# A change to a kernel

A Trainium2 kernel in Tile for eight cores. Each change is traced through the code before it is run; then its result is given, and at the end why.

## The inputs

From the reference program:

~~~python
kernel_name = 'mk_vit_tower_cls_d1_tok_img1024_r4_911b40'
~~~

The reference program's inputs, by name, type and shape, before any split over the cores:

~~~text
x: bfloat16 [32, 3, 256, 256]
cls_tok: bfloat16 [1, 1, 256]
L0_tok_scharr: bfloat16 [2, 1, 3, 3]
L0_attn_W1: bfloat16 [256, 1024]
L0_attn_b1: bfloat16 [1024]
L0_attn_W2: bfloat16 [256, 256]
L0_attn_b2: bfloat16 [256]
L0_attn_gamma: bfloat16 [256]
L0_attn_beta: bfloat16 [256]
L0_ffn_r1_w: bfloat16 [128, 262]
L0_ffn_r1_b: bfloat16 [128]
L0_ffn_r2_w: bfloat16 [32, 128]
L0_ffn_w_up: bfloat16 [32, 1024, 256]
L0_ffn_w_down: bfloat16 [32, 256, 512]
L0_ffn_a_up: bfloat16 [16, 256, 256]
L0_ffn_a_down: bfloat16 [16, 256, 128]
~~~

## The kernel

This version passes the check below. Parts that the changes do not touch are left out, as marked.

~~~python
import contextlib
from concourse import mybir
import concourse.bass as bass
F32 = mybir.dt.float32
F16 = mybir.dt.float16
BF = mybir.dt.bfloat16
I32 = mybir.dt.int32
A = mybir.ActivationFunctionType
O = mybir.AluOpType
X = mybir.AxisListType.X
SHARD = ("core_a", "core_b", "hbm")
ALL = [list(range(8))]
S = 257
# ... lines 14 to 22 left out
def kernel(tc, ins, outs):
    nc = tc.nc
    out = outs[0]
    V, P_, AC, T = nc.vector, nc.gpsimd, nc.scalar, nc.tensor
    xall = nc.dram_tensor("xall", [8, 9, 128, 256], BF)
    yall = nc.dram_tensor("yall", [8, 4, 3, 128, 256], BF)
    ev = nc.dram_tensor("ev", [8, 128, 9, 256], BF)
    idxd = nc.dram_tensor("idxd", [4, 336], I32)
    with (
# ... lines 32 to 38 stand in the diff
        nc.scalar.dma_start(out=vraw[0:8, :], in_=ins["L0_attn_b1"][:].rearrange("(a p) -> a p", p=128))
        nc.scalar.dma_start(out=vraw[8:10, :], in_=ins["L0_attn_gamma"][:].rearrange("(a p) -> a p", p=128))
        nc.scalar.dma_start(out=vraw[10:12, :], in_=ins["L0_attn_beta"][:].rearrange("(a p) -> a p", p=128))
        nc.scalar.dma_start(out=vraw[12:13, :], in_=ins["L0_ffn_r1_b"][:].rearrange("(a p) -> a p", p=128))
        kraw = C.tile([128, 18], BF, name="kraw")
        nc.scalar.dma_start(out=kraw[:], in_=ins["L0_tok_scharr"][:].rearrange("a b c d -> (a b c d)").partition_broadcast(128))
        clsb = C.tile([128, 256], BF, name="clsb")
        nc.scalar.dma_start(out=clsb[:], in_=ins["cls_tok"][:].rearrange("a b c -> (a b c)").partition_broadcast(128))
        w1 = C.tile([128, 2, 1024], BF, name="w1")
        xt = []
        for b in range(4):
            t = FA.tile([128, 3, 2, 256], BF, name=f"xt{b}")
            xt.append(t)
        nc.sync.dma_start(out=xt[0][:], in_=ins["x"][0].rearrange("c (p t) w -> p c t w", t=2))
        nc.sync.dma_start(out=w1[:], in_=ins["L0_attn_W1"][:].rearrange("(a p) n -> p a n", p=128))
        b1v = C.tile([1, 256], BF, name="b1v")
        nc.scalar.dma_start(out=b1v[:], in_=ins["L0_attn_b1"][256:512].unsqueeze(0))
        for b in range(1, 4):
            nc.sync.dma_start(out=xt[b][:], in_=ins["x"][b].rearrange("c (p t) w -> p c t w", t=2))
        w2b = C.tile([128, 2, 256], BF, name="w2b")
        nc.scalar.dma_start(out=w2b[:], in_=ins["L0_attn_W2"][:].rearrange("(a p) n -> p a n", p=128))
        b2b = C.tile([128, 256], BF, name="b2b")
        nc.scalar.dma_start(out=b2b[:], in_=ins["L0_attn_b2"][:].partition_broadcast(128))
        r1b = C.tile([128, 262], BF, name="r1b")
        nc.scalar.dma_start(out=r1b[:], in_=ins["L0_ffn_r1_w"][:])
        r2b = C.tile([32, 128], BF, name="r2b")
        nc.scalar.dma_start(out=r2b[:], in_=ins["L0_ffn_r2_w"][:])
        wur = B.tile([128, 4, 8, 256], BF, name="wur")
        wdr = B.tile([128, 4, 2, 512], BF, name="wdr")
        aur = B.tile([128, 2, 2, 256], BF, name="aur")
        adr = B.tile([128, 2, 2, 128], BF, name="adr")
        for e in range(4):
            nc.sync.dma_start(out=wur[:, e], in_=ins["L0_ffn_w_up"][e].rearrange("(a p) c -> p a c", p=128))
            nc.sync.dma_start(out=wdr[:, e], in_=ins["L0_ffn_w_down"][e].rearrange("(a p) c -> p a c", p=128))
        for g in range(2):
            nc.sync.dma_start(out=aur[:, g], in_=ins["L0_ffn_a_up"][g].rearrange("(a p) c -> p a c", p=128))
            nc.sync.dma_start(out=adr[:, g], in_=ins["L0_ffn_a_down"][g].rearrange("(a p) c -> p a c", p=128))
        ones = C.tile([128, 256], F32, name="ones")
        V.memset(ones[:], 1.0)
        id32 = C.tile([128, 128], F32, name="id32")
        P_.affine_select(out=id32[:], in_=ones[:, :128], pattern=[[1, 128]], compare_op=O.is_equal, fill=0.0, base=0, channel_multiplier=-1)
        id16 = C.tile([128, 128], F16, name="id16")
        V.tensor_copy(out=id16[:], in_=id32[:])
        idb = C.tile([128, 128], BF, name="idb")
        V.tensor_copy(out=idb[:], in_=id32[:])
        sup = C.tile([128, 128], F32, name="sup")
# ... lines 85 to 90 stand in the diff
        def kv(ky):
            return kb[:, :, ky, :].unsqueeze(3).to_broadcast([128, 2, 3, 128])
        def ev_(m):
            return m[:].unsqueeze(1).unsqueeze(1).to_broadcast([128, 2, 3, 128])
        Mee = C.tile([128, 2, 3, 128], BF, name="Mee")
        V.tensor_tensor(out=Mee[:], in0=ev_(id32), in1=kv(1), op=O.mult)
        Moe = C.tile([128, 2, 3, 128], BF, name="Moe")
        Meo = C.tile([128, 2, 3, 128], BF, name="Meo")
        tb1 = W.tile([128, 2, 3, 128], F32, name="tb1", bufs=1)
        tb2 = W.tile([128, 2, 3, 128], F32, name="tb2", bufs=1)
        P_.tensor_tensor(out=tb1[:], in0=ev_(sup), in1=kv(0), op=O.mult)
        P_.tensor_tensor(out=tb2[:], in0=ev_(id32), in1=kv(2), op=O.mult)
        V.tensor_tensor(out=Moe[:], in0=tb1[:], in1=tb2[:], op=O.add)
        tb1 = W.tile([128, 2, 3, 128], F32, name="tb1", bufs=1)
        tb2 = W.tile([128, 2, 3, 128], F32, name="tb2", bufs=1)
        V.tensor_tensor(out=tb1[:], in0=ev_(sdn), in1=kv(2), op=O.mult)
        V.tensor_tensor(out=tb2[:], in0=ev_(id32), in1=kv(0), op=O.mult)
        V.tensor_tensor(out=Meo[:], in0=tb1[:], in1=tb2[:], op=O.add)
        bands = {(0, 0): Mee, (1, 1): Mee, (1, 0): Moe, (0, 1): Meo}
        halfn = C.tile([128, 16], F32, name="halfn")
        P_.memset(halfn[:], -0.5)
        halfp = C.tile([128, 16], F32, name="halfp")
        P_.memset(halfp[:], 0.5)
        tiny = C.tile([128, 1], F32, name="tiny")
        P_.memset(tiny[:], 1e-6)
        onesr = C.tile([1, 128], BF, name="onesr")
        P_.memset(onesr[:], 1.0)
        mk = C.tile([128, 2, 16], F32, name="mk")
        o216 = ones[:, :32].rearrange("p (a b) -> p a b", a=2)
        P_.affine_select(out=mk[:], in_=o216, pattern=[[128, 2], [-16, 16]], compare_op=O.is_ge, fill=0.0, base=0, channel_multiplier=1)
        P_.affine_select(out=mk[:], in_=mk[:], pattern=[[-128, 2], [16, 16]], compare_op=O.is_ge, fill=0.0, base=15, channel_multiplier=-1)
        mkr = C.tile([16, 256], F32, name="mkr")
        P_.affine_select(out=mkr[:], in_=ones[:16, :], pattern=[[1, 256]], compare_op=O.is_ge, fill=0.0, base=0, channel_multiplier=-16)
        P_.affine_select(out=mkr[:], in_=mkr[:], pattern=[[-1, 256]], compare_op=O.is_ge, fill=0.0, base=15, channel_multiplier=16)
        pe = C.tile([128, 2], F32, name="pe")
        V.tensor_reduce(out=pe[:], in_=mk[:, 0, :].rearrange("p (a e) -> p e a", e=2)[:, :, 0:4], axis=X, op=O.add)
        gh = FA.tile([128, 4, 2, 258], BF, name="gh")
        gl = FA.tile([128, 4, 2, 258], BF, name="gl")
        for t in (gh, gl):
            P_.memset(t[:, :, :, 0:1], 0.0)
            P_.memset(t[:, :, :, 257:258], 0.0)
        vp = [C.tile([128, 2, 512], F16, name=f"vp{i}") for i in range(2)]
        for t in vp:
            P_.memset(t[:], 0.0)
        h0 = FA.tile([128, 9, 256], F32, name="h0")
        h2 = B.tile([128, 9, 256], F32, name="h2")
# ... lines 137 to 153 stand in the diff
            T.transpose(pt[:, :13], v32[:], id32[:13, :13])
            cols = C.tile([128, 13], F32, name="cols")
            V.tensor_copy(out=cols[:], in_=pt[:, :13])
            w2f = W.tile([128, 2, 256], F32, name="w2f", bufs=1)
            V.tensor_copy(out=w2f[:], in_=w2b[:])
            gw = W.tile([128, 2, 256], F32, name="gw", bufs=1)
            for a in range(2):
                V.tensor_scalar(out=gw[:, a, :], in0=w2f[:, a, :], scalar1=cols[:, 8 + a:9 + a], scalar2=None, op0=O.mult)
            m256 = C.tile([128, 128], F32, name="m256")
            V.memset(m256[:], 1.0 / 256)
            pt = pg([128, 256])
            for a in range(2):
                T.matmul(pt[:], m256[:], gw[:, a, :], start=(a == 0), stop=(a == 1))
            Wy = C.tile([128, 2, 257], F16, name="Wy")
            Wl = C.tile([128, 2, 256], F16, name="Wl")
            for a in range(2):
                V.tensor_tensor(out=gw[:, a, :], in0=gw[:, a, :], in1=pt[:], op=O.subtract)
                V.tensor_copy(out=Wy[:, a, :256], in_=gw[:, a, :])
                V.tensor_tensor(out=Wl[:, a, :], in0=gw[:, a, :], in1=Wy[:, a, :256], op=O.subtract)
            P_.memset(Wy[:, :, 256:257], 1.0 / 256)
            cinv = C.tile([128, 1], BF, name="cinv")
            P_.memset(cinv[:], 1.0 / 256)
            btr = W.tile([128, 2, 128], F32, name="btr")
            for a in range(2):
                V.tensor_scalar(out=btr[:, a, :], in0=ones[:, :128], scalar1=cols[:, 10 + a:11 + a], scalar2=None, op0=O.mult)
            pt = pg([128, 256])
            for a in range(2):
                T.matmul(pt[:], btr[:, a, :], w2f[:, a, :], start=(a == 0), stop=(a == 1))
            bW = C.tile([128, 256], F32, name="bW")
            V.tensor_tensor(out=bW[:], in0=pt[:], in1=b2b[:], op=O.add)
            def ln_stats(src, mv):
                st = W.tile([128, 6], F32, name="st")
                V.bn_stats(out=st[:], in_=src)
                V.bn_aggr(out=mv, in_=st[:])
            def rsq(dst, src, n, eps, np_=128):
                ve = W.tile([128, 4], F32, name="ve")
                V.tensor_scalar(out=ve[:np_, :n], in0=src, scalar1=eps, scalar2=None, op0=O.add)
                P_.tensor_tensor(out=dst, in0=ve[:np_, :n], in1=halfn[:np_, :n], op=O.pow)
            V.tensor_copy(out=h0[:, 8, :], in_=clsb[:])
# ... lines 193 to 195 left out
            rsq(crs[:], cmv[:, 1:2], 1, 1e-5)
            xnc = C.tile([128, 256], F16, name="xnc")
            V.tensor_scalar(out=xnc[:], in0=h0[:, 8, :], scalar1=cmv[:, 0:1], scalar2=crs[:, 0:1], op0=O.subtract, op1=O.mult)
            xcT = C.tile([128, 2, 16], F16, name="xcT")
            pt = pg([128, 2, 128], F16)
            for a in range(2):
                T.transpose(pt[:, a, :], xnc[:, a * 128:(a + 1) * 128], id16[:])
            V.tensor_copy(out=xcT[:], in_=pt[:, :, :16])
            pt = pg([128, 8])
            for t in range(8):
                for a in range(2):
                    T.matmul(pt[:, t:t + 1], w1[:, a, t * 128:(t + 1) * 128], xcT[:, a, 0:1], start=(a == 0), stop=(a == 1))
            pre = C.tile([128, 8], F32, name="pre")
            V.tensor_tensor(out=pre[:], in0=pt[:], in1=cols[:, 0:8], op=O.add)
            pc = C.tile([128, 8], F32, name="pc")
            AC.activation(out=pc[:], in_=pre[:], func=A.Silu)
            kcb = C.tile([128, 2, 16], F16, name="kcb")
            qcb = C.tile([128, 2, 16], F16, name="qcb")
            for a in range(2):
                V.tensor_scalar(out=qcb[:, a, :], in0=mk[:, a, :], scalar1=pc[:, 4 + a:5 + a], scalar2=None, op0=O.mult)
                V.tensor_scalar(out=kcb[:, a, :], in0=mk[:, a, :], scalar1=pc[:, 6 + a:7 + a], scalar2=None, op0=O.mult)
            pt = pg([128, 128])
# ... lines 218 to 221 left out
            V.tensor_tensor(out=qk[:], in0=pc[:, 4:6], in1=pc[:, 6:8], op=O.mult)
            pt = pg([128, 2])
            T.matmul(pt[:], bo[:], qk[:], start=True, stop=True)
            scc = C.tile([128, 2], F32, name="scc")
            AC.activation(out=scc[:], in_=pt[:], func=A.Silu)
            avcc = C.tile([128, 2], F32, name="avcc")
            V.tensor_tensor(out=avcc[:], in0=scc[:], in1=pc[:, 2:4], op=O.mult)
            pt = pg([16, 256])
            for a in range(2):
                T.matmul(pt[:], xcT[:, a, :], w1[:, a, 256:512], start=(a == 0), stop=False)
            T.matmul(pt[:], onesr[:, :16], b1v[:], start=False, stop=True)
            vcr = C.tile([16, 256], F32, name="vcr")
# ... lines 234 to 401 stand in the diff
            t0 = W.tile([128, 1], F32, name="t0")
            V.tensor_scalar(out=t0[:], in0=r1f[:, 260:261], scalar1=16.0, scalar2=None, op0=O.mult)
            V.scalar_tensor_tensor(out=r1s[:, 0:1], in0=r1f[:, 257:258], scalar=float((256.0 / 255.0) ** 0.5), in1=t0[:], op0=O.mult, op1=O.add)
            V.tensor_copy(out=r1s[:, 1:3], in_=r1f[:, 258:260])
            V.tensor_scalar(out=r1s[:, 3:4], in0=r1f[:, 261:262], scalar1=1.0 / 256, scalar2=None, op0=O.mult)
            pt = pg([128, 3, 128])
            for a in range(2):
                T.transpose(pt[:, a, :], r1f[:, a * 128:(a + 1) * 128], id32[:])
            T.transpose(pt[:4, 2, :], r1s[:], id32[:])
            r1T = C.tile([128, 2, 128], F32, name="r1T")
            V.tensor_copy(out=r1T[:], in_=pt[:, :2, :])
            r1sT = C.tile([4, 128], F32, name="r1sT")
            V.tensor_copy(out=r1sT[:], in_=pt[:4, 2, :])
            r2f = W.tile([32, 128], F32, name="r2f")
            V.tensor_copy(out=r2f[:], in_=r2b[:])
            pt = pg([128, 32])
# ... lines 418 to 436 stand in the diff
            V.memset(lg[:, 8, 1:2], 1.0)
            V.tensor_copy(out=lg[:, :8, :], in_=pl[:, :8, :])
            V.tensor_copy(out=lg[:4, 8, :], in_=pl[:4, 8, :])
        def bc(t, sh):
            return t[:].unsqueeze(2).to_broadcast(sh)
        sh = [128, 9, 32]
        mx = C.tile([128, 9], F32, name="mx")
        V.tensor_reduce(out=mx[:], in_=lg[:], axis=X, op=O.max)
        V.tensor_tensor(out=lg[:], in0=lg[:], in1=bc(mx, sh), op=O.subtract)
        ex = FA.tile([128, 9, 32], F32, name="ex")
        AC.activation(out=ex[:], in_=lg[:], func=A.Exp)
        sm = C.tile([128, 9], F32, name="sm")
        V.tensor_reduce(out=sm[:], in_=ex[:], axis=X, op=O.add)
        rs = C.tile([128, 9], F32, name="rs")
        V.reciprocal(out=rs[:], in_=sm[:])
        mk1 = B.tile([128, 9, 32], F32, name="mk1")
        V.tensor_scalar(out=mk1[:], in0=lg[:], scalar1=0.0, scalar2=None, op0=O.is_ge)
        pr_ = FA.tile([128, 9, 32], F32, name="pr_")
        V.tensor_tensor(out=pr_[:], in0=ex[:], in1=bc(rs, sh), op=O.mult)
        e2 = FA.tile([128, 9, 32], F32, name="e2")
        V.scalar_tensor_tensor(out=e2[:].rearrange("p a b -> p (a b)"), in0=mk1[:].rearrange("p a b -> p (a b)"), scalar=-2.0, in1=ex[:].rearrange("p a b -> p (a b)"), op0=O.mult, op1=O.add)
        m2 = C.tile([128, 9], F32, name="m2")
        V.tensor_reduce(out=m2[:], in_=e2[:], axis=X, op=O.max)
        mk2 = B.tile([128, 9, 32], F32, name="mk2")
        V.tensor_tensor(out=mk2[:], in0=e2[:], in1=bc(m2, sh), op=O.is_ge)
        wt1 = C.tile([128, 9], F32, name="wt1")
        V.tensor_scalar(out=wt1[:], in0=m2[:], scalar1=1.0, scalar2=None, op0=O.add)
        V.reciprocal(out=wt1[:], in_=wt1[:])
        wt2 = C.tile([128, 9], F32, name="wt2")
        V.tensor_tensor(out=wt2[:], in0=m2[:], in1=wt1[:], op=O.mult)
        rt = FA.tile([128, 9, 32], F32, name="rt")
        V.tensor_tensor(out=rt[:], in0=mk1[:], in1=mk2[:], op=O.max)
        ssend = B.tile([128, 8, 4, 9], F32, name="ssend")
        V.memset(ssend[:], 0.0)
# ... lines 471 to 483 stand in the diff
        V.tensor_copy(out=cb[:], in_=cbi[:])
        cb_b = cb[:].unsqueeze(1).to_broadcast(sh)
        cbs = []
        for k, m in enumerate((mk1, mk2)):
            t = W.tile(sh, F32, name="tt", bufs=1)
            V.tensor_tensor(out=t[:], in0=m[:], in1=cb_b, op=O.mult)
            r = C.tile([128, 9], F32, name=f"cbs{k}")
            V.tensor_reduce(out=r[:], in_=t[:], axis=X, op=O.add)
            cbs.append(r)
        ES.close()
        W = ES.enter_context(tc.tile_pool(name="wb", bufs=2))
        B = ES.enter_context(tc.tile_pool(name="bb", bufs=1))
        wuT = B.tile([128, 4, 2, 1024], BF, name="wuT")
        auT = B.tile([128, 2, 2, 256], BF, name="auT")
        wdT = B.tile([128, 4, 4, 256], BF, name="wdT")
        adT = B.tile([128, 2, 256], BF, name="adT")
# ... lines 500 to 502 left out
        P_.iota(k3i[:], pattern=[[0, 4], [1, 3]], base=1, channel_multiplier=0)
        k3 = C.tile([128, 12], F32, name="k3")
        V.tensor_copy(out=k3[:], in_=k3i[:])
        lo = C.tile([128, 4], F32, name="lo")
        V.memset(lo[:], 0.0)
        with (
            tc.tile_pool(name="pg2", bufs=2, space=bass.MemoryType.PSUM) as PG,
            tc.tile_pool(name="pw", bufs=2, space=bass.MemoryType.PSUM) as PW,
        ):
            step = 0.25
            for it in range(12):
                thr = W.tile([128, 4, 3], F32, name="thr")
                V.scalar_tensor_tensor(out=thr[:], in0=k3[:].rearrange("p (e k) -> p e k", e=4), scalar=step, in1=lo[:].unsqueeze(2).to_broadcast([128, 4, 3]), op0=O.mult, op1=O.add)
                cnt = W.tile([128, 12], F32, name="cnt")
                for e in range(4):
                    for k in range(3):
                        jk3 = W.tile([128, 8, 9], BF, name="jk3")
                        V.tensor_scalar(out=jk3[:], in0=sall[:, :, e, :], scalar1=thr[:, e, k:k + 1], scalar2=0.0, op0=O.is_ge, op1=O.add, accum_out=cnt[:, e * 3 + k:e * 3 + k + 1])
                pt = PG.tile([128, 12], F32, name="g")
# ... lines 522 to 557 left out
            pp = PG.tile([128, 288], F32, name="g")
# ... lines 559 to 596 left out
            with tc.collective(replica_groups=ALL, shared_outs=[ridr[:]], sems=1) as cc:
                inc = cc.remote_dma_broadcast_einops(ridr[:].rearrange("p x j -> p (x j)"), rid[:].rearrange("p r e j -> p (r e j)"), remote_sem=cc.sems[0], rearrange="R p (S x) -> S p (R x)", sizes={"x": 36})
                cc.wait_inc(cc.sems[0], inc, acquire=[ridr[:]])
# ... lines 600 to 631 left out
        with (
            tc.tile_pool(name="pu", bufs=4, space=bass.MemoryType.PSUM) as PU,
            tc.tile_pool(name="pt", bufs=2, space=bass.MemoryType.PSUM) as PT,
            tc.tile_pool(name="pd", bufs=2, space=bass.MemoryType.PSUM) as PD,
        ):
# ... lines 637 to 641 left out
            with tc.collective(replica_groups=ALL, shared_outs=[yall[:]], sems=4) as cc:
                incs = []
                for e in range(4):
# ... lines 645 to 674 left out
                    incs.append(cc.remote_dma_broadcast_einops(yall[:, e], yes[e][:], remote_sem=cc.sems[e], repeat="R p t f -> S R t p f"))
                for e in range(4):
                    cc.wait_inc(cc.sems[e], incs[e], acquire=[yall[:]])
# ... lines 678 to 692 left out
        for j in range(9):
            gs = []
            for k in range(2):
                gt = W.tile([128, 256], BF, name=f"gt{k}", bufs=4)
# ... lines 697 to 700 left out
        with tc.collective(replica_groups=ALL, shared_outs=[ev[:]], sems=1) as cc:
            inc = cc.remote_dma_broadcast_einops(ev[:], fin[:], remote_sem=cc.sems[0], repeat="R p a f -> S R p a f")
            cc.wait_inc(cc.sems[0], inc, acquire=[ev[:]])
# ... lines 704 to 707 left out
~~~

## The check

Each version is built for the chip and then run in the instruction-level simulator with its race detector on. The run must end, and the outputs must be finite and agree with the reference within bounds. A version can fail by a data race, a semaphore race, a deadlock, NaN or inf, wrong values, a read of memory that it has not written, or a refusal by the build. The simulator fills memory that was never written with NaN and refuses most reads of bytes that still belong to an earlier tile. Tile gives a tile its slot at its first write; tiles of one tag take their slots in the order in which the code first writes them, while other ready work may be reordered; a deadlock over slots is found when the kernel is built. The race detector takes semaphore waits and drains, with what follows from them, as order. Queue order serves between TensorE's matmuls and transposes, except in the row-tile case below; on another engine it does not order a compute instruction's write after an earlier compute instruction's read, whatever the distance. It also counts as data races, when nothing orders them, two engines on one PSUM bank and 32-partition quadrant, reads included; two matmuls from different row tiles of one tiling mode into one bank and quadrant; and two Pool instructions in which different Q7 cores both read or both write the same 16 partitions, the cores being counted from each operand's start partition. A wait on an engine's compute instruction covers its earlier compute instructions. Most reads of SBUF or PSUM bytes last written under another tensor's name are refused, padding included.

## Change 1, to the kernel above

~~~diff
--- before.py
+++ after.py
@@ -32,7 +32,9 @@
         tc.tile_pool(name="c", bufs=1) as C,
         tc.tile_pool(name="big", bufs=1) as B,
         contextlib.ExitStack() as ES,
+        contextlib.ExitStack() as ES2,
     ):
+        B0 = B
         W = ES.enter_context(tc.tile_pool(name="wf", bufs=2))
         FA = ES.enter_context(tc.tile_pool(name="fa", bufs=1))
         vraw = C.tile([13, 128], BF, name="vraw")
@@ -85,6 +87,12 @@
         P_.affine_select(out=sup[:], in_=ones[:, :128], pattern=[[1, 128]], compare_op=O.is_equal, fill=0.0, base=-1, channel_multiplier=-1)
         sdn = C.tile([128, 128], F32, name="sdn")
         P_.affine_select(out=sdn[:], in_=ones[:, :128], pattern=[[1, 128]], compare_op=O.is_equal, fill=0.0, base=1, channel_multiplier=-1)
+        gid = C.tile([128, 3, 2, 128], BF, name="gid")
+        for c, gw_ in enumerate((0.2989, 0.587, 0.114)):
+            gi32 = W.tile([128, 128], F32, name="gi32")
+            V.tensor_scalar(out=gi32[:], in0=id32[:], scalar1=gw_, scalar2=None, op0=O.mult)
+            V.tensor_copy(out=gid[:, c, 0, :], in_=gi32[:])
+            V.tensor_tensor(out=gid[:, c, 1, :], in0=gi32[:], in1=gid[:, c, 0, :], op=O.subtract)
         kb = C.tile([128, 2, 3, 3], F32, name="kb")
         V.tensor_scalar(out=kb[:].rearrange("p a b c -> p (a b c)"), in0=kraw[:], scalar1=0.5, scalar2=None, op0=O.mult)
         bands = {}
@@ -137,17 +145,18 @@
         xfb = B.tile([128, 9, 256], BF, name="xfb")
         P_.memset(xfb[:, 8, :], 0.0)
         P_.memset(h2[:, 8, :], 0.0)
-        xfT = FA.tile([128, 2, 1028], F32, name="xfT")
-        rsT = FA.tile([4, 1028], F32, name="rsT")
         zc = C.tile([128, 2, 4], F16, name="zc")
         zc2 = C.tile([128, 2, 4], BF, name="zc2")
         with (
-            tc.tile_pool(name="pg", bufs=3, space=bass.MemoryType.PSUM) as PG,
+            tc.tile_pool(name="pg", bufs=2, space=bass.MemoryType.PSUM) as PG,
+            tc.tile_pool(name="py", bufs=1, space=bass.MemoryType.PSUM) as PY,
             tc.tile_pool(name="psc", bufs=2, space=bass.MemoryType.PSUM) as PS,
             tc.tile_pool(name="pav", bufs=1, space=bass.MemoryType.PSUM) as PA,
         ):
             def pg(shape, dt=F32):
                 return PG.tile(shape, dt, name="g")
+            def py(shape, dt=F32):
+                return PY.tile(shape, dt, name="y")
             v32 = C.tile([13, 128], F32, name="v32")
             V.tensor_copy(out=v32[:], in_=vraw[:])
             pt = pg([128, 16])
@@ -234,168 +243,6 @@
             AC.activation(out=vcr[:], in_=pt[:], func=A.Silu)
             vcb = C.tile([16, 256], F16, name="vcb")
             V.tensor_tensor(out=vcb[:], in0=vcr[:], in1=mkr[:], op=O.mult)
-            def finish_tok(j, yp, rz, np_, st2):
-                hb = W.tile([128, 256], F32, name="hb")
-                P_.tensor_tensor(out=hb[:np_], in0=h0[:np_, j, :], in1=bW[:np_], op=O.add)
-                V.scalar_tensor_tensor(out=h2[:np_, j, :], in0=yp[:np_, :256], scalar=rz, in1=hb[:np_], op0=O.mult, op1=O.add)
-            def ln2(js, np_, col0):
-                n = len(js)
-                mv = W.tile([128, 2, 2], F32, name="mv2")
-                for i, j in enumerate(js):
-                    st = W.tile([128, 6], F32, name="st")
-                    V.bn_stats(out=st[:np_], in_=h2[:np_, j, :])
-                    V.bn_aggr(out=mv[:np_, i, :], in_=st[:np_])
-                r2 = W.tile([128, 2], F32, name="r2")
-                rsq(r2[:np_, :n], mv[:np_, :n, 1], n, 1e-5, np_)
-                sd = W.tile([128, 2], F32, name="sd")
-                P_.tensor_tensor(out=sd[:np_, :n], in0=mv[:np_, :n, 1], in1=halfp[:np_, :n], op=O.pow)
-                rst = W.tile([128, 2, 4], F32, name="rst")
-                V.tensor_tensor(out=rst[:np_, :n, 0], in0=sd[:np_, :n], in1=r2[:np_, :n], op=O.mult)
-                px = pg([128, 2, 256])
-                pr = pg([4, 256])
-                for i, j in enumerate(js):
-                    xf = W.tile([128, 256], F32, name="xf")
-                    V.tensor_scalar(out=xf[:np_], in0=h2[:np_, j, :], scalar1=mv[:np_, i, 0:1], scalar2=r2[:np_, i:i + 1], op0=O.subtract, op1=O.mult)
-                    P_.tensor_copy(out=xfb[:np_, j, :], in_=xf[:np_])
-                    V.tensor_reduce(out=rst[:np_, i, 1:2], in_=xf[:np_], axis=X, op=O.min)
-                    V.tensor_reduce(out=rst[:np_, i, 2:3], in_=xf[:np_], axis=X, op=O.max)
-                    jk = W.tile([128, 256], BF, name="jk")
-                    spc = W.tile([128, 2], F32, name="spc")
-                    V.tensor_scalar(out=jk[:np_], in0=xf[:np_], scalar1=1e-6, scalar2=0.0, op0=O.is_lt, op1=O.add, accum_out=spc[:np_, 0:1])
-                    V.tensor_scalar(out=jk[:np_], in0=xf[:np_], scalar1=-1e-6, scalar2=0.0, op0=O.is_le, op1=O.add, accum_out=spc[:np_, 1:2])
-                    V.tensor_tensor(out=rst[:np_, i, 3:4], in0=spc[:np_, 0:1], in1=spc[:np_, 1:2], op=O.subtract)
-                    for a in range(2):
-                        T.transpose(px[:, a, i * np_:(i + 1) * np_], xf[:np_, a * 128:(a + 1) * 128], id32[:np_, :np_])
-                    T.transpose(pr[:, i * np_:(i + 1) * np_], rst[:np_, i, :], id32[:np_, :np_])
-                w = n * np_
-                AC.copy(out=xfT[:, :, col0:col0 + w], in_=px[:, :, :w])
-                V.tensor_copy(out=rsT[:, col0:col0 + w], in_=pr[:, :w])
-            for b in range(4):
-                x3 = xt[b][:].rearrange("p c t w -> p c (t w)")
-                g = W.tile([128, 2, 256], F32, name="g")
-                gf = g[:].rearrange("p a b -> p (a b)")
-                V.tensor_scalar(out=gf, in0=x3[:, 0, :], scalar1=0.2989, scalar2=None, op0=O.mult)
-                V.scalar_tensor_tensor(out=gf, in0=x3[:, 1, :], scalar=0.587, in1=gf, op0=O.mult, op1=O.add)
-                V.scalar_tensor_tensor(out=gf, in0=x3[:, 2, :], scalar=0.114, in1=gf, op0=O.mult, op1=O.add)
-                AC.copy(out=gh[:, b, :, 1:257], in_=g[:])
-                P_.tensor_tensor(out=gl[:, b, :, 1:257], in0=g[:], in1=gh[:, b, :, 1:257], op=O.subtract)
-                mv = W.tile([128, 2, 2], F32, name="mv1")
-                for op in range(2):
-                    pe_ = pg([128, 2, 256])
-                    for oc in range(2):
-                        n = 0
-                        for ip in range(2):
-                            for kx in range(3):
-                                for gt in (gh, gl):
-                                    T.matmul(pe_[:, oc, :], bands[(ip, op)][:, oc, kx, :], gt[:, b, ip, kx:kx + 256], start=(n == 0), stop=(n == 11))
-                                    n += 1
-                    j = b * 2 + op
-                    ab = W.tile([128, 2, 256], F32, name="ab")
-                    AC.activation(out=ab[:], in_=pe_[:], func=A.Abs)
-                    V.tensor_tensor(out=h0[:, j, :], in0=ab[:, 0, :], in1=ab[:, 1, :], op=O.add)
-                    ln_stats(h0[:, j, :], mv[:, op, :])
-                r1 = W.tile([128, 2], F32, name="r1")
-                rsq(r1[:], mv[:, :, 1], 2, 1e-5)
-                px = pg([128, 2, 256], F16)
-                for op in range(2):
-                    xn = W.tile([128, 256], F16, name="xn")
-                    V.tensor_scalar(out=xn[:], in0=h0[:, b * 2 + op, :], scalar1=mv[:, op, 0:1], scalar2=r1[:, op:op + 1], op0=O.subtract, op1=O.mult)
-                    for a in range(2):
-                        T.transpose(px[:, a, op * 128:(op + 1) * 128], xn[:, a * 128:(a + 1) * 128], id16[:])
-                xnT = W.tile([128, 2, 256], F16, name="xnT")
-                V.tensor_copy(out=xnT[:], in_=px[:])
-                fm = {}
-                for nm, base in (("q", 4), ("k", 6), ("u", 0)):
-                    pp = pg([128, 2, 256])
-                    d = W.tile([128, 2, 256], F16, name=nm + "T")
-                    for t in range(2):
-                        for a in range(2):
-                            T.matmul(pp[:, t, :], w1[:, a, (base + t) * 128:(base + t + 1) * 128], xnT[:, a, :], start=(a == 0), stop=(a == 1))
-                        AC.activation(out=d[:, t, :], in_=pp[:, t, :], func=A.Silu, bias=cols[:, base + t:base + t + 1])
-                    fm[nm] = d
-                qm = []
-                for e in range(2):
-                    t = W.tile([128, 2, 256], F16, name=f"qm{e}")
-                    V.tensor_scalar(out=t[:], in0=fm["q"][:], scalar1=pe[:, e:e + 1], scalar2=None, op0=O.mult)
-                    qm.append(t)
-                vpb = vp[b % 2]
-                pp = pg([128, 2, 256])
-                for kt in range(2):
-                    for a in range(2):
-                        T.matmul(pp[:, kt, :], xnT[:, a, kt * 128:(kt + 1) * 128], w1[:, a, 256:512], start=(a == 0), stop=False)
-                    T.matmul(pp[:, kt, :], onesr[:], b1v[:], start=False, stop=True)
-                    vw = bass.AP(vpb[:].tensor, vpb[:, kt, 0:1].offset, [list(vpb[:].ap[0]), [64, 8], [48, 2], [1, 16]])
-                    AC.activation(out=vw, in_=pp[:, kt, :].rearrange("p (a e d) -> p a e d", a=8, e=2), func=A.Silu)
-                ps_ = pg([16, 256])
-                for a in range(2):
-                    T.matmul(ps_[:], kcb[:, a, :], fm["q"][:, a, :], start=(a == 0), stop=(a == 1))
-                sc16 = W.tile([16, 256], F16, name="sc16")
-                AC.activation(out=sc16[:], in_=ps_[:], func=A.Silu)
-                pq = pg([128, 2, 16])
-                for kt in range(2):
-                    for a in range(2):
-                        T.matmul(pq[:, kt, :], fm["k"][:, a, kt * 128:(kt + 1) * 128], qcb[:, a, :], start=(a == 0), stop=(a == 1))
-                ac = W.tile([128, 2, 16], F16, name="ac")
-                AC.activation(out=ac[:], in_=pq[:], func=A.Silu)
-                av = PA.tile([128, 2, 256], F32, name="av")
-                for ht in range(2):
-                    T.matmul(av[:, ht, :], vcb[:, ht * 128:(ht + 1) * 128], sc16[:], start=True, stop=False, skip_group_check=True)
-                    for kt in range(2):
-                        for gp in range(2):
-                            sp = PS.tile([128, 2, 2, 256], F32, name="sp")
-                            for e in range(2):
-                                for gi in range(2):
-                                    r0 = 32 * (gp * 2 + gi)
-                                    T.matmul(sp[:, gi, e, :], fm["k"][r0:r0 + 32, ht, kt * 128:(kt + 1) * 128], qm[e][r0:r0 + 32, ht, :], start=True, stop=True, skip_group_check=True)
-                            at = W.tile([128, 2, 2, 256], F16, name="at", bufs=3)
-                            AC.activation(out=at[:], in_=sp[:], func=A.Silu)
-                            for e in range(2):
-                                for gi in range(2):
-                                    gg = gp * 2 + gi
-                                    h = ht * 8 + gg * 2 + e
-                                    T.matmul(av[32 * gg:32 * gg + 32, ht, :], vpb[:, kt, h * 32:(h + 1) * 32], at[:, gi, e, :], start=False, stop=(kt == 1 and e == 1), skip_group_check=True)
-                pa = pg([128, 2])
-                for ht in range(2):
-                    for gg in range(4):
-                        n = 0
-                        for kt in range(2):
-                            for e in range(2):
-                                h = ht * 8 + gg * 2 + e
-                                T.matmul(pa[32 * gg:32 * gg + 32, ht:ht + 1], vpb[:, kt, h * 32:(h + 1) * 32], ac[:, kt, h:h + 1], start=(n == 0), stop=(n == 3), skip_group_check=True)
-                                n += 1
-                avc = W.tile([128, 2], F32, name="avc")
-                V.tensor_tensor(out=avc[:], in0=pa[:], in1=avcc[:], op=O.add)
-                V.tensor_tensor(out=zc[:, :, b], in0=avc[:], in1=pc[:, 0:2], op=O.mult)
-                zT = W.tile([128, 2, 256], F16, name="zT")
-                V.tensor_tensor(out=zT[:], in0=av[:], in1=fm["u"][:], op=O.mult)
-                zq = W.tile([128, 2, 256], BF, name="zq")
-                P_.tensor_tensor(out=zq[:], in0=zT[:], in1=zT[:], op=O.mult)
-                def ystage(zTv, zqv, np_, js):
-                    n = len(js)
-                    s2 = W.tile([128, 2, 2], F32, name="s2")
-                    yps = []
-                    for i, j in enumerate(js):
-                        yp = pg([128, 258])
-                        for ht in range(2):
-                            T.matmul(yp[:np_, 0:257], zTv(ht, i), Wy[:, ht, :], start=(ht == 0), stop=False, skip_group_check=True)
-                            T.matmul(yp[:np_, 0:256], zTv(ht, i), Wl[:, ht, :], start=False, stop=(ht == 1), skip_group_check=True)
-                        for ht in range(2):
-                            T.matmul(yp[:np_, 257:258], zqv(ht, i), cinv[:], start=False, stop=(ht == 1), skip_group_check=True)
-                        V.tensor_copy(out=s2[:np_, i, :], in_=yp[:np_, 256:258])
-                        yps.append(yp)
-                    vr = W.tile([128, 2], F32, name="vr")
-                    V.tensor_tensor(out=vr[:np_, :n], in0=s2[:np_, :n, 0], in1=s2[:np_, :n, 0], op=O.mult)
-                    V.tensor_tensor(out=vr[:np_, :n], in0=s2[:np_, :n, 1], in1=vr[:np_, :n], op=O.subtract)
-                    V.tensor_scalar(out=vr[:np_, :n], in0=vr[:np_, :n], scalar1=0.0, scalar2=None, op0=O.max)
-                    rz = W.tile([128, 2], F32, name="rz")
-                    rsq(rz[:np_, :n], vr[:np_, :n], n, 1e-5 * S * S, np_)
-                    for i, j in enumerate(js):
-                        finish_tok(j, yps[i], rz[:np_, i:i + 1], np_, None)
-                ystage(lambda ht, i: zT[:, ht, i * 128:(i + 1) * 128], lambda ht, i: zq[:, ht, i * 128:(i + 1) * 128], 128, [2 * b, 2 * b + 1])
-                ln2([2 * b, 2 * b + 1], 128, b * 256)
-            V.tensor_tensor(out=zc2[:], in0=zc[:], in1=zc[:], op=O.mult)
-            ystage(lambda ht, i: zc[:, ht, :], lambda ht, i: zc2[:, ht, :], 4, [8])
-            ln2([8], 4, 1024)
             r1f = W.tile([128, 262], F32, name="r1f", bufs=1)
             V.tensor_copy(out=r1f[:], in_=r1b[:])
             r1s = W.tile([128, 4], F32, name="r1s")
@@ -418,19 +265,224 @@
             T.transpose(pt[:], r2f[:], id32[:32, :32])
             r2T = C.tile([128, 32], F32, name="r2T")
             V.tensor_copy(out=r2T[:], in_=pt[:])
+            st_ = {}
+            def front(b):
+                pgr = pg([128, 2, 256])
+                n = 0
+                for c in range(3):
+                    for hl in range(2):
+                        T.matmul(pgr[:], gid[:, c, hl, :], xt[b][:, c, :, :], start=(n == 0), stop=(n == 5))
+                        n += 1
+                V.tensor_copy(out=gh[:, b, :, 1:257], in_=pgr[:])
+                V.tensor_tensor(out=gl[:, b, :, 1:257], in0=pgr[:], in1=gh[:, b, :, 1:257], op=O.subtract)
+                yield
+                mv = W.tile([128, 2, 2], F32, name="mv1")
+                for op in range(2):
+                    j = b * 2 + op
+                    pe_ = pg([128, 2, 256])
+                    for oc in range(2):
+                        n = 0
+                        for gt in (gh, gl):
+                            for ip in range(2):
+                                for kx in range(3):
+                                    T.matmul(pe_[:, oc, :], bands[(ip, op)][:, oc, kx, :], gt[:, b, ip, kx:kx + 256], start=(n == 0), stop=(n == 11))
+                                    n += 1
+                        if oc == 0:
+                            yield
+                    ab = W.tile([128, 2, 256], F32, name="ab")
+                    AC.activation(out=ab[:], in_=pe_[:], func=A.Abs)
+                    P_.tensor_tensor(out=h0[:, j, :], in0=ab[:, 0, :], in1=ab[:, 1, :], op=O.add)
+                    ln_stats(h0[:, j, :], mv[:, op, :])
+                    yield
+                r1 = W.tile([128, 2], F32, name="r1")
+                rsq(r1[:], mv[:, :, 1], 2, 1e-5)
+                px = pg([128, 2, 256], F16)
+                for op in range(2):
+                    xn = W.tile([128, 256], F16, name="xn")
+                    V.tensor_scalar(out=xn[:], in0=h0[:, b * 2 + op, :], scalar1=mv[:, op, 0:1], scalar2=r1[:, op:op + 1], op0=O.subtract, op1=O.mult)
+                    for a in range(2):
+                        T.transpose(px[:, a, op * 128:(op + 1) * 128], xn[:, a * 128:(a + 1) * 128], id16[:])
+                xnT = W.tile([128, 2, 256], F16, name="xnT")
+                V.tensor_copy(out=xnT[:], in_=px[:])
+                fm = {}
+                def proj(nm, base):
+                    pp = pg([128, 2, 256])
+                    d = W.tile([128, 2, 256], F16, name=nm + "T")
+                    for t in range(2):
+                        for a in range(2):
+                            T.matmul(pp[:, t, :], w1[:, a, (base + t) * 128:(base + t + 1) * 128], xnT[:, a, :], start=(a == 0), stop=(a == 1))
+                    for t in range(2):
+                        AC.activation(out=d[:, t, :], in_=pp[:, t, :], func=A.Silu, bias=cols[:, base + t:base + t + 1])
+                    fm[nm] = d
+                proj("k", 6)
+                proj("q", 4)
+                qm = []
+                for e in range(2):
+                    t = W.tile([128, 2, 256], F16, name=f"qm{e}")
+                    V.tensor_scalar(out=t[:], in0=fm["q"][:], scalar1=pe[:, e:e + 1], scalar2=None, op0=O.mult)
+                    qm.append(t)
+                yield
+                vpb = vp[b % 2]
+                pp = pg([128, 2, 256])
+                for kt in range(2):
+                    for a in range(2):
+                        T.matmul(pp[:, kt, :], xnT[:, a, kt * 128:(kt + 1) * 128], w1[:, a, 256:512], start=(a == 0), stop=False)
+                    T.matmul(pp[:, kt, :], onesr[:], b1v[:], start=False, stop=True)
+                for kt in range(2):
+                    vw = bass.AP(vpb[:].tensor, vpb[:, kt, 0:1].offset, [list(vpb[:].ap[0]), [64, 8], [48, 2], [1, 16]])
+                    AC.activation(out=vw, in_=pp[:, kt, :].rearrange("p (a e d) -> p a e d", a=8, e=2), func=A.Silu)
+                proj("u", 0)
+                for op in range(2):
+                    P_.tensor_tensor(out=h0[:, b * 2 + op, :], in0=h0[:, b * 2 + op, :], in1=bW[:], op=O.add)
+                ps_ = pg([16, 256])
+                for a in range(2):
+                    T.matmul(ps_[:], kcb[:, a, :], fm["q"][:, a, :], start=(a == 0), stop=(a == 1))
+                sc16 = W.tile([16, 256], F16, name="sc16")
+                AC.activation(out=sc16[:], in_=ps_[:], func=A.Silu)
+                pq = pg([128, 2, 16])
+                for kt in range(2):
+                    for a in range(2):
+                        T.matmul(pq[:, kt, :], fm["k"][:, a, kt * 128:(kt + 1) * 128], qcb[:, a, :], start=(a == 0), stop=(a == 1))
+                ac = W.tile([128, 2, 16], F16, name="ac")
+                AC.activation(out=ac[:], in_=pq[:], func=A.Silu)
+                st_[b] = (fm, qm, vpb, sc16, ac)
+                yield
+            def ychunks(zTv, zqv, np_, js, col0):
+                n = len(js)
+                s2 = W.tile([128, 2, 2], F32, name="s2")
+                vr = W.tile([128, 2], F32, name="vr")
+                rz = W.tile([128, 2], F32, name="rz")
+                mv = W.tile([128, 2, 2], F32, name="mv2")
+                for i, j in enumerate(js):
+                    yp = py([128, 258])
+                    for ht in range(2):
+                        T.matmul(yp[:np_, 0:257], zTv(ht, i), Wy[:, ht, :], start=(ht == 0), stop=False, skip_group_check=True)
+                        T.matmul(yp[:np_, 0:256], zTv(ht, i), Wl[:, ht, :], start=False, stop=(ht == 1), skip_group_check=True)
+                    for ht in range(2):
+                        T.matmul(yp[:np_, 257:258], zqv(ht, i), cinv[:], start=False, stop=(ht == 1), skip_group_check=True)
+                    V.tensor_copy(out=s2[:np_, i, :], in_=yp[:np_, 256:258])
+                    V.tensor_tensor(out=vr[:np_, i:i + 1], in0=s2[:np_, i, 0:1], in1=s2[:np_, i, 0:1], op=O.mult)
+                    V.tensor_tensor(out=vr[:np_, i:i + 1], in0=s2[:np_, i, 1:2], in1=vr[:np_, i:i + 1], op=O.subtract)
+                    V.tensor_scalar(out=vr[:np_, i:i + 1], in0=vr[:np_, i:i + 1], scalar1=0.0, scalar2=1e-5 * S * S, op0=O.max, op1=O.add)
+                    P_.tensor_tensor(out=rz[:np_, i:i + 1], in0=vr[:np_, i:i + 1], in1=halfn[:np_, :1], op=O.pow)
+                    V.scalar_tensor_tensor(out=h2[:np_, j, :], in0=yp[:np_, :256], scalar=rz[:np_, i:i + 1], in1=h0[:np_, j, :], op0=O.mult, op1=O.add)
+                    st = W.tile([128, 6], F32, name="st")
+                    V.bn_stats(out=st[:np_], in_=h2[:np_, j, :])
+                    V.bn_aggr(out=mv[:np_, i, :], in_=st[:np_])
+                    yield
+                r2 = W.tile([128, 2], F32, name="r2")
+                rsq(r2[:np_, :n], mv[:np_, :n, 1], n, 1e-5, np_)
+                sd = W.tile([128, 2], F32, name="sd")
+                P_.tensor_tensor(out=sd[:np_, :n], in0=mv[:np_, :n, 1], in1=halfp[:np_, :n], op=O.pow)
+                rst = W.tile([128, 2, 4], F32, name="rst")
+                xf = W.tile([128, 2, 256], F32, name="xf")
+                px = py([128, 2, 256])
+                for i, j in enumerate(js):
+                    V.tensor_scalar(out=xf[:np_, i, :], in0=h2[:np_, j, :], scalar1=mv[:np_, i, 0:1], scalar2=r2[:np_, i:i + 1], op0=O.subtract, op1=O.mult)
+                    for a in range(2):
+                        T.transpose(px[:, a, i * np_:(i + 1) * np_], xf[:np_, i, a * 128:(a + 1) * 128], id32[:np_, :np_])
+                w = n * np_
+                xfT = W.tile([128, 2, 256], F32, name="xfT")
+                V.tensor_copy(out=xfT[:, :, :w], in_=px[:, :, :w])
+                V.tensor_reduce(out=rst[:np_, :n, 1:2], in_=xf[:np_, :n, :], axis=X, op=O.min)
+                V.tensor_reduce(out=rst[:np_, :n, 2:3], in_=xf[:np_, :n, :], axis=X, op=O.max)
+                jk = W.tile([128, 2, 256], BF, name="jk")
+                jk2 = W.tile([128, 256], BF, name="jk2")
+                for i, j in enumerate(js):
+                    P_.tensor_copy(out=xfb[:np_, j, :], in_=xf[:np_, i, :])
+                    P_.tensor_scalar(out=jk[:np_, i, :], in0=xf[:np_, i, :], scalar1=0.0, scalar2=1e-6, op0=O.abs_max, op1=O.is_lt)
+                    V.tensor_scalar(out=jk2[:np_], in0=jk[:np_, i, :], scalar1=0.0, scalar2=0.0, op0=O.add, op1=O.add, accum_out=rst[:np_, i, 3:4])
+                V.tensor_tensor(out=rst[:np_, :n, 0], in0=sd[:np_, :n], in1=r2[:np_, :n], op=O.mult)
+                yield
+                pr = py([4, 256])
+                for i in range(n):
+                    T.transpose(pr[:, i * np_:(i + 1) * np_], rst[:np_, i, :], id32[:np_, :np_])
+                rsT = W.tile([4, 256], F32, name="rsT")
+                V.tensor_copy(out=rsT[:, :w], in_=pr[:, :w])
+                yield
+                ph = py([128, 256])
+                for a in range(2):
+                    T.matmul(ph[:, :w], r1T[:, a, :], xfT[:, a, :w], start=(a == 0), stop=False)
+                T.matmul(ph[:, :w], r1sT[:], rsT[:, :w], start=False, stop=True)
+                V.tensor_copy(out=hid[:, col0:col0 + w], in_=ph[:, :w])
+                yield
+            def tail(b, zT, zq):
+                for x in ychunks(lambda ht, i: zT[:, ht, i * 128:(i + 1) * 128], lambda ht, i: zq[:, ht, i * 128:(i + 1) * 128], 128, [2 * b, 2 * b + 1], b * 256):
+                    yield
+                incx.append(cc.remote_dma_broadcast_einops(xall[:, 2 * b:2 * b + 2], xfb[:, 2 * b:2 * b + 2, :], remote_sem=cc.sems[b], repeat="R p a f -> S R a p f"))
+            def scores(b, fills):
+                fm, qm, vpb, sc16, ac = st_[b]
+                av = PA.tile([128, 2, 256], F32, name="av")
+                units = [(ht, kt, gp) for ht in range(2) for kt in range(2) for gp in range(2)]
+                def sc(ht, kt, gp):
+                    sp = PS.tile([128, 2, 2, 256], F32, name="sp")
+                    for e in range(2):
+                        for gi in range(2):
+                            r0 = 32 * (gp * 2 + gi)
+                            T.matmul(sp[:, gi, e, :], fm["k"][r0:r0 + 32, ht, kt * 128:(kt + 1) * 128], qm[e][r0:r0 + 32, ht, :], start=True, stop=True, skip_group_check=True)
+                    at = W.tile([128, 2, 2, 256], F16, name="at", bufs=3)
+                    last[0] = AC.activation(out=at[:], in_=sp[:], func=A.Silu)
+                    return at
+                at = sc(*units[0])
+                for n, (ht, kt, gp) in enumerate(units):
+                    nxt = sc(*units[n + 1]) if n < 7 else None
+                    if kt == 0 and gp == 0:
+                        T.matmul(av[:, ht, :], vcb[:, ht * 128:(ht + 1) * 128], sc16[:], start=True, stop=False, skip_group_check=True)
+                    for e in range(2):
+                        for gi in range(2):
+                            gg = gp * 2 + gi
+                            h = ht * 8 + gg * 2 + e
+                            T.matmul(av[32 * gg:32 * gg + 32, ht, :], vpb[:, kt, h * 32:(h + 1) * 32], at[:, gi, e, :], start=False, stop=(kt == 1 and e == 1), skip_group_check=True)
+                    at = nxt
+                    for f in fills:
+                        next(f, None)
+                zT = W.tile([128, 2, 256], F16, name="zT")
+                V.tensor_tensor(out=zT[:], in0=av[:], in1=fm["u"][:], op=O.mult)
+                zq = W.tile([128, 2, 256], BF, name="zq")
+                P_.tensor_tensor(out=zq[:], in0=zT[:], in1=zT[:], op=O.mult)
+                pa = py([128, 2])
+                for ht in range(2):
+                    for gg in range(4):
+                        n = 0
+                        for kt in range(2):
+                            for e in range(2):
+                                h = ht * 8 + gg * 2 + e
+                                T.matmul(pa[32 * gg:32 * gg + 32, ht:ht + 1], vpb[:, kt, h * 32:(h + 1) * 32], ac[:, kt, h:h + 1], start=(n == 0), stop=(n == 3), skip_group_check=True)
+                                n += 1
+                avc = W.tile([128, 2], F32, name="avc")
+                V.tensor_tensor(out=avc[:], in0=pa[:], in1=avcc[:], op=O.add)
+                V.tensor_tensor(out=zc[:, :, b], in0=avc[:], in1=pc[:, 0:2], op=O.mult)
+                return tail(b, zT, zq)
+            last = [None]
+            incx = []
             hid = FA.tile([128, 1028], F32, name="hid")
-            for b in range(5):
-                n = 256 if b < 4 else 4
-                cs = slice(b * 256, b * 256 + n)
-                ph = pg([128, 256])
-                for a in range(2):
-                    T.matmul(ph[:, :n], r1T[:, a, :], xfT[:, a, cs], start=(a == 0), stop=False)
-                T.matmul(ph[:, :n], r1sT[:], rsT[:, cs], start=False, stop=True)
-                AC.activation(out=hid[:, cs], in_=ph[:, :n], func=A.Gelu, bias=cols[:, 12:13])
+            P_.tensor_tensor(out=h0[:, 8, :], in0=h0[:, 8, :], in1=bW[:], op=O.add)
+            sall = B0.tile([128, 8, 4, 9], F32, name="sall")
+            cc = ES2.enter_context(tc.collective(replica_groups=ALL, shared_outs=[xall[:], sall[:]], sems=6))
+            for _ in front(0):
+                pass
+            tl = iter(())
+            for b in range(4):
+                fr = front(b + 1) if b < 3 else iter(())
+                nt = scores(b, [tl, fr])
+                for f in (tl, fr):
+                    for _ in f:
+                        pass
+                tl = nt
+            V.tensor_tensor(out=zc2[:], in0=zc[:], in1=zc[:], op=O.mult)
+            for _ in tl:
+                pass
+            for _ in ychunks(lambda ht, i: zc[:, ht, :], lambda ht, i: zc2[:, ht, :], 4, [8], 1024):
+                pass
+            hg = FA.tile([128, 1028], F32, name="hg")
+            for c0, c1 in ((0, 768), (768, 1028)):
+                gi_ = AC.activation(out=hg[:, c0:c1], in_=hid[:, c0:c1], func=A.Gelu, bias=cols[:, 12:13])
+                if c0 == 0:
+                    tc.add_manual_dep(gi_.ins, last[0].ins.name, mybir.DependencyInfo(mybir.DependencyClass.NoSync, mybir.DependencyReason.DATA), reason="act table")
             pl = pg([128, 9, 32])
             for j in range(9):
                 n = 128 if j < 8 else 4
-                T.matmul(pl[:n, j, :], hid[:, j * 128:j * 128 + n], r2T[:], start=True, stop=True)
+                T.matmul(pl[:n, j, :], hg[:, j * 128:j * 128 + n], r2T[:], start=True, stop=True)
             lg = FA.tile([128, 9, 32], F32, name="lg")
             V.memset(lg[:, 8, :], 0.0)
             V.memset(lg[:, 8, 0:1], 2.0)
@@ -471,13 +523,14 @@
         sv = ssend[:].rearrange("p c e j -> p (c e) j")
         V.tensor_tensor(out=sv[:, :, :8].rearrange("p x j -> p j x"), in0=pr_[:, :8, :], in1=rt[:, :8, :], op=O.mult)
         V.tensor_tensor(out=sv[:4, :, 8], in0=pr_[:4, 8, :], in1=rt[:4, 8, :], op=O.mult)
-        sall = B.tile([128, 8, 4, 9], F32, name="sall")
-        with tc.collective(replica_groups=ALL, shared_outs=[sall[:]], sems=1) as cc:
-            inc = cc.remote_dma_broadcast_einops(sall[:].rearrange("p r e j -> p (r e j)"), ssend[:].rearrange("p r e j -> p (r e j)"), remote_sem=cc.sems[0], rearrange="R p (S x) -> S p (R x)", sizes={"x": 36})
-            cc.wait_inc(cc.sems[0], inc, acquire=[sall[:]])
-        with tc.collective(replica_groups=ALL, shared_outs=[xall[:]], sems=1) as cc:
-            inc = cc.remote_dma_broadcast_einops(xall[:], xfb[:], remote_sem=cc.sems[0], repeat="R p a f -> S R a p f")
-            cc.wait_inc(cc.sems[0], inc, acquire=[xall[:]])
+        if True:
+            inc = cc.remote_dma_broadcast_einops(sall[:].rearrange("p r e j -> p (r e j)"), ssend[:].rearrange("p r e j -> p (r e j)"), remote_sem=cc.sems[5], rearrange="R p (S x) -> S p (R x)", sizes={"x": 36})
+            incc = cc.remote_dma_broadcast_einops(xall[:, 8:9], xfb[:, 8:9, :], remote_sem=cc.sems[4], repeat="R p a f -> S R a p f")
+            cc.wait_inc(cc.sems[5], inc, acquire=[sall[:]])
+            for b in range(4):
+                cc.wait_inc(cc.sems[b], incx[b], acquire=[xall[:]])
+            cc.wait_inc(cc.sems[4], incc, acquire=[xall[:]])
+            ES2.close()
         cbi = C.tile([128, 32], I32, name="cbi")
         P_.iota(cbi[:], pattern=[[1536, 8], [0, 4]], base=0, channel_multiplier=0)
         cb = C.tile([128, 32], F32, name="cb")
~~~

### Trace

1. Hunks in order.
   - Pool header: adds `ES2` and `B0 = B`.
   - Constants: `gid` [128,3,2,128] BF (C) and `gi32` (W).
   - PSUM: drops FA `xfT` and `rsT`; `pg` bufs 3→2; new pool `py`, bufs 1, tag "y".
   - Deletes the old per-image loop.
   - Adds generators `front`, `ychunks`, `tail`, function `scores`, a collective with 6 semaphores opened early, `hid` by copy then Gelu into `hg`, and a manual dependency.
   - Send hunk: `sall` moved up to `B0`; five `xall` sends and one `sall` send; waits; `ES2.close()`.

2. PSUM banks. `pg` 2 and `py` 1. `psc` holds [128,2,2,256] F32 = 4 KiB = 2 banks, times 2 = 4. `pav` 1. The sum is 8 of 8 banks, each tile within its size.

3. SBUF per partition.
   - Added: `gid` 1536, `gi32` 2×512, `xf` +2048, W `xfT` 2×2048, `rsT` 2×1024, `jk` +1024, `jk2` 1024, `hg` 4112; total 16912.
   - Freed: FA `xfT` 8224, `rsT` 4112, `hb` 2048, `g` 4096, plus small ones; at least 18480.
   - `sall` stays in the same pool, since `B` is rebound only after `ES.close()`. Use falls.

4. Do the generators finish before their results are needed? `front` yields once after the gray copy, twice per `op` (4), once after `qm`, once at the end: 7. `ychunks` for two tiles yields 2+1+1+1 = 5. `scores` calls `next` on each fill 8 times, so the eighth call ends `front` and the sixth runs the `tail` send. At b=0 `tl` is empty; at b=3 `fr` is empty, and the last tail is drained after the loop. `st_[b+1]` is stored before `scores(b+1)` reads it.

5. Can the single "y" slot lock? `yp` is last read by the `h2` `scalar_tensor_tensor` before the yield; `px` by the `xfT` copy before `pr`; `pr` by the `rsT` copy; `ph` by the `hid` copy. `pa` is written after the eight fills, when the previous tail has ended. No "y" tile outlives a yield, so code order is itself a schedule that frees each slot before its next first write.

6. And "g" with two slots? `pe_` lives across the yield at `oc == 0`, but only `front` uses `pg` there; tail uses `py`, scores use `PS` and `PA`. `px`, `pp`, `ps_`, `pq` are each read soon after. In the printed setup one `pt` is live at a time. Setup lines 193 to 195 and 218 to 221 are left out.

7. W tags with two slots. `kT`, `uT`, `qm`, `sc16`, `ac` of image b are last used in `scores(b)`, `qT` already in `front(b)`; `front(b+1)` takes the other slot, and `front(b+2)` begins in `scores(b+1)`. `zT(b)` is read by the tail during `scores(b+1)`, with `zT(b+1)` written after. `at` has three slots and at most two are live. `vp[b % 2]` is rewritten by `front(b+2)`, emitted after `pa(b)` read it. "st" is shared by both generators but dies at each `bn_aggr`.

8. Accumulation in `av`. `start=True` for ht=1 clears the written bits of the whole bank. The Trainium skill's PSUM page says the clearing covers the 2 KiB bank on the written quadrants. Units run ht outermost, so at n=4 all ht=0 additions (n=0..3) are already issued; prefetched `sc` touches only `sp`. The ht=0 data stays. In `yp`, column 257 uses `start=False` after the first matmul cleared the bank, so it overwrites once and then adds.

9. Row tiles. `sp[:, gi, e, :]` puts each `gi` in its own 2 KiB bank; both `e` share one row tile. Slot reuse waits for the `Silu` read. The narrow `r1sT` matmul (K=4) starts at partition 0. No two row tiles of one mode meet in a bank without an intervening reader's wait.

10. Gray by TensorE: `pgr` is 512 fp32 columns, one bank, six matmuls, start at n=0 and stop at n=5. `gid` splits each weight into bf16 high and low parts, leaving error near 2^-17, comparable to the `gh`/`gl` split that follows. VectorE reads `pgr` as its only PSUM input each time. Could routing near a threshold flip? The shift is of the old rounding's size, so a flip is possible but not shown.

11. Arithmetic of the rest. `h0 += bW` comes after `xn` has read `h0`, on the same tile, so Tile orders it; `h0[:, 8]` likewise after `xnc`. Then `yp*rz + h0` equals the old sum. `max 0` then `+ eps` then `pow -0.5` equals `rsq`. The count of `max(|x|,0) < 1e-6` equals the old difference of two counts; 0/1 are exact in bf16 and `accum_out` is F32. `rst` columns 0 to 3 are all written before `T.transpose(pr...)`.

12. Engine legality. Pool operands `ab`, `vr`, `halfn`, `xf`, `jk`, `h0`, `bW` are all SBUF, starting at partition 0, so the Q7 cores agree on partitions. Pool `abs_max` with `is_lt` is new; the Trainium skill does not say whether Pool takes it. `tensor_reduce` to `[np,n,1]` from `[np,n,256]` has matching counts; the printed code uses both the [p,1] form and the dropped-axis form.

13. Unwritten bytes. For [8], w=4: `xfT[:, :, :4]` and `rsT[:, :4]` are written and read with the same extents, and `hid[:, 1024:1028]` is written before the Gelu reads `hid[:, 768:1028]`. `xfb[:, 8]` was memset before its four rows are replaced. `hg` is filled by 0–768 and 768–1028. `zc` has all four columns before `zc2`.

14. Collective. Semaphores 0–3 serve images, 4 the class slice, 5 `sall`; each wait uses its own `inc`, so no increment can fill another's wait. Are sends safe while `xfb` is still written? Image b sends slices 2b and 2b+1, written before the send; later writes touch other slices. `xall[:, 2b:2b+2]` is [8,2,128,256], matching `S R a p f`. All six are waited before `ES2.close()`, with `acquire` on each. Compute inside an open collective also occurs at `yall`. The removed two collectives' waits return here. The PSUM pools close while it is open; nothing printed ties them to it.

15. Manual dependency: `gi_.ins` to `last[0].ins.name`, NoSync on ACT. `add_manual_dep(from_inst, to_inst.name)` leaves the direction to reading. If the Gelu waits for the last `Silu`, it agrees with data flow, since that Silu comes earlier in code. The reverse is not a data cycle through `hid[:, :768]`, which needs images 0–2 only; yet it could clash with slot order. The comment "act table" and code order suit the first reading.

16. Weighing: no printed line gives a certain fault. The riskiest new access is the early collective with sends of `xfb` in the middle of the pipeline; separate slices and one semaphore per send close it. Remaining doubt lies in the manual edge, the Pool `abs_max` and the early-opened collective. The forecast is a pass.

Verdict before the run: it passes the check (chance of passing: 75 in 100).

### Result

The version was refused by the build.

~~~text
AssertionError: tensor_scalar on nc.gpsimd: op0=abs_max and op1=is_lt must each be one of bypass, add, subtract, mult, max, min, is_equal, is_gt, is_ge, is_le, is_lt, the Pool engine's TENSOR_SCALAR op set (neuron-cc: NCC_IXCG966 "Instruction engine check failed (Pool)"; a bit-vector op pair is a Vector-engine-only form there, NCC_IBIR766). not_equal and the bit-vector ops run on nc.vector.tensor_scalar; divide, pow, mod and abs_max on neither engine's tensor_scalar
~~~

## Trying a fix

The build refuses `tensor_scalar on nc.gpsimd` with `op0=abs_max` and `op1=is_lt`. In `ychunks` one line has this pair: `P_.tensor_scalar(out=jk[:np_, i, :], ...)`. `is_lt` is in the listed Pool set; `abs_max` is not, and the message bars it from VectorE's `tensor_scalar` too, so changing the engine alone cannot help. Step 12 left this operation open. No other printed line uses `abs_max`. One repair is to mark exactly the elements with -1e-6 < x < 1e-6 before `jk2` sums them. Two comparisons do that: Pool writes x < 1e-6 into `jk`, and VectorE multiplies it by x > -1e-6. Squaring would round near the threshold; the comparisons do not, and part of the work stays on Pool.

~~~diff
--- before.py
+++ after.py
@@ -391,5 +391,6 @@
                 for i, j in enumerate(js):
                     P_.tensor_copy(out=xfb[:np_, j, :], in_=xf[:np_, i, :])
-                    P_.tensor_scalar(out=jk[:np_, i, :], in0=xf[:np_, i, :], scalar1=0.0, scalar2=1e-6, op0=O.abs_max, op1=O.is_lt)
+                    P_.tensor_scalar(out=jk[:np_, i, :], in0=xf[:np_, i, :], scalar1=1e-6, scalar2=1.0, op0=O.is_lt, op1=O.mult)
+                    V.scalar_tensor_tensor(out=jk[:np_, i, :], in0=xf[:np_, i, :], scalar=-1e-6, in1=jk[:np_, i, :], op0=O.is_gt, op1=O.mult)
                     V.tensor_scalar(out=jk2[:np_], in0=jk[:np_, i, :], scalar1=0.0, scalar2=0.0, op0=O.add, op1=O.add, accum_out=rst[:np_, i, 3:4])
                 V.tensor_tensor(out=rst[:np_, :n, 0], in0=sd[:np_, :n], in1=r2[:np_, :n], op=O.mult)
~~~

`is_lt` and `mult` are both in the listed Pool set, and the product of two 0/1 values is exact in bf16. The new VectorE instruction overwrites `jk` in place, element for element, and Tile orders it after Pool's write and before the sum. No tile is added. The remaining risk is a second fault that the refusal hid: the manual edge, the early collective, or values near a routing threshold. Chance of passing: 66 in 100.

The patched version passed the check.

The run confirms that the two comparisons, with `is_lt` and `mult` on Pool, build and that the whole version passes the simulator's check; the patched version was not run on a chip. The patch cures the fault for the check and adds no order beyond the data's own. It gives up part of the move to Pool: each slice takes one more VectorE instruction. No other printed line needs mending.

## Why change 1 failed

The rule is on the ops of a `tensor_scalar`: on Pool, each of `op0` and `op1` must belong to the set that the message lists. It is not a rule for every Pool instruction: the printed Pool `tensor_tensor` lines use `pow`, which that set lacks. The rule comes from the build's message. Before the change, `ln2` counted with two `V.tensor_scalar` lines, `is_lt` against 1e-6 and `is_le` against -1e-6, and subtracted the counts, so no absolute value was needed.

On a chip. The build refuses this version, so no program exists and nothing reaches a chip.

The trace in hindsight. Step 12 stopped short. It singled out the right operation, "Pool `abs_max` with `is_lt` is new", and left its legality open. Step 16 counted it as remaining doubt and still forecast a pass, which in effect assumed the op legal. Its statement that no printed line gives a certain fault is false, since the printed `abs_max` line is refused.

The printed code gave a warning short of proof. Every printed Pool elementwise op before the change is a `tensor_tensor`, `tensor_copy`, `memset`, `affine_select` or `iota`, and `abs_max` occurs in no other printed line. Neither the form nor the op had a printed precedent, and knowledge of the Pool op set would have settled it.

Step 15 left the direction of the manual edge to reading, with no line to close it. The patched version keeps that edge and passed, which shows the edge harmless to the check but not which way it runs. The bank count in step 2 (2+1+4+1 = 8) and the yield counts in step 4 (7 and 5) recount correctly.

To carry over. When a change moves an elementwise step to Pool `tensor_scalar`, check `op0` and `op1` each against that engine's op set; `abs_max` is refused there and, by the message, on VectorE's `tensor_scalar` too.
